# A change to a kernel

A Trainium2 kernel in raw Bass. Each change is traced through the code before it is run; then its result is given, and at the end why.

## The inputs

From the reference program:

~~~python
kernel_name = 'mk_gnn_preln_d1_gnn_r8_00ccca'
_drawn_inputs = setup_inputs
def setup_inputs(seed: int=0):
    np.random.seed(seed)
    _w = jnp.asarray
    def _rec_inputs():
        import jax
        import jax.numpy as jnp
        _gk = jax.random.key(seed)
        x = -0.0003713 + 1 * jax.random.normal(jax.random.fold_in(_gk, 1), (6250, 256), jnp.float32)
        _s = jax.random.randint(jax.random.fold_in(_gk, 2), (50000,), 0, 6250, jnp.int32)
        _d = jax.random.randint(jax.random.fold_in(_gk, 3), (50000,), 0, 6250, jnp.int32)
        _loop = jnp.arange(6250, dtype=jnp.int32)
        src = jnp.concatenate([_s, _d, _loop])
        dst = jnp.concatenate([_d, _s, _loop])
        _o = jnp.argsort(dst, stable=True)
        src = src[_o]
        dst = dst[_o]
        edge_attr_64 = -9.77346e-05 + 0.999888 * jax.random.normal(jax.random.fold_in(_gk, 12), (106250, 64), jnp.float32)
        return (x, src, dst, edge_attr_64)
    x, src, dst, edge_attr_64 = _rec_inputs()
    def _L0_gnn_setup():
        import jax, jax.numpy as jnp
        import numpy as np
        ALPHA = 0.2
        key = jax.random.key(seed)
        ks = jax.random.split(key, 6)
        N, E, F_IN, F_OUT, E_DIM = (6250, 100000, 256, 256, 64)
        h = jax.random.normal(ks[0], (N, F_IN), dtype=jnp.float32)
        e_feat = jax.random.normal(ks[1], (E, E_DIM), dtype=jnp.float32)
        W = jax.random.normal(ks[2], (F_OUT, F_IN), dtype=jnp.float32) * (1.0 / np.sqrt(F_IN))
        A = jax.random.normal(ks[3], (1, 2 * F_OUT + E_DIM), dtype=jnp.float32) * 0.05
        src = jax.random.randint(ks[4], (E,), 0, N, dtype=jnp.int32)
        dst = jax.random.randint(ks[5], (E,), 0, N, dtype=jnp.int32)
        return {'h': h, 'e_feat': e_feat, 'W': W, 'A': A, 'src': src, 'dst': dst}
    _L0_gnn_all = _L0_gnn_setup()
    _L0_gnn_in = {k: v for k, v in _L0_gnn_all.items() if k in ('W', 'A')}
    del _L0_gnn_all
    return {'x': x, 'src': src, 'dst': dst, 'edge_attr_64': edge_attr_64, 'L0_gnn_W': _L0_gnn_in['W'], 'L0_gnn_A': _L0_gnn_in['A']}
def setup_inputs(seed=0):
    import zlib
    import numpy as np
    out = dict(_drawn_inputs(seed))
    spreads = {}
    factors = {}
    for name, (base, spread) in spreads.items():
        noise = np.random.default_rng([zlib.crc32(name.encode()), seed]).standard_normal(out[name].shape)
        drawn = base * np.exp(spread * noise) if base else spread * noise
        out[name] = jnp.asarray(drawn.astype(out[name].dtype))
    for name, factor in factors.items():
        out[name] = (out[name] * factor).astype(out[name].dtype)
    return out
~~~

## The kernel

This version passes the check below. Parts that the changes do not touch are left out, as marked.

~~~python
from contextlib import ExitStack
import concourse.bass as bass
from concourse import mybir
from concourse.alu_op_type import AluOpType as ALU
ACT = mybir.ActivationFunctionType
F32 = mybir.dt.float32
BF16 = mybir.dt.bfloat16
I32 = mybir.dt.int32
I16 = mybir.dt.int16
AX = mybir.AxisListType
SLOPE = 0.2
EPS = 1e-5
BIG = 2.0 ** 100
TINY = 1e-30
UNROLL = 4
HALO = 64
SHARED = 6
PAD_NODE = 10 ** 6
def on_row(table, index_column):
    return dict(in_=table, in_offset=bass.IndirectOffsetOnAxis(ap=index_column, axis=0), out_offset=None)
class Step:
    def __init__(self, c, i=None):
        self.c, self.i = c, i
    def times(self, m, add=0):
        rest = m * self.c + add
        if self.i is None:
            return rest
        assert rest >= 0, "a wait's value stays above zero"
        return UNROLL * m * self.i + rest
    def turns(self, n, d=0):
        rest = (self.c + d) // n
        return rest if self.i is None else UNROLL // n * self.i + rest
    def plus(self, d):
        return Step(self.c + d, self.i)
def wait(engine, semaphore, value):
    if not isinstance(value, int) or value > 0:
        engine.wait_ge(semaphore, value)
def gnn_kernel(nc, x, src, dst, edge_attr, W, A, out):
    N, F = x.shape
    E, FE = edge_attr.shape
    WN = CH = 125
    NW, NC = N // WN, E // CH
    assert N == NW * WN and E == NC * CH and F == 256
    KF = F // 128
    ONE, S, ROW = F, F + 1, F + 2
    NT, GRP = 10, 5
    NS = NW // NT
    NP, ON_PE = 3, 6
    ON_DVE = NT - ON_PE
    NH = 3
    FRONT_P = 112
    assert ON_PE == 2 * NP
    ST = F + 3
    G = NC // NW
    NB = NW + 1
    FRONT = 192
    PADDED = FRONT + CH * (NB * G - 2) + CH + HALO
    BACK = PADDED - FRONT - E
    BACK_ROWS = next(r for r in (16, 15, 14, 13, 12, 11, 10, 9, 8) if BACK % r == 0 and BACK // r + FRONT // 16 <= 256)
    EP = E // CH
# ... lines 61 to 63 left out
    RB = NC // 10
    RB_P = RB // 16 * 16
    dst_pad = nc.dram_tensor("dst_pad", (PADDED,), I32).ap()
    dst16_pad = nc.dram_tensor("dst16_pad", (NB * G * CH,), I16).ap()
    r_pad = nc.dram_tensor("r_pad", (PADDED,), F32).ap()
    table = nc.dram_tensor("node_table", (N, ROW), F32).ap()
    state = nc.dram_tensor("node_state", (N, ST), F32).ap()
    with ExitStack() as top:
        def sb(name, shape, dt, where=top):
            return where.enter_context(nc.sbuf_tensor(name, shape, dt))
        def ps(name, shape, where=top):
            return where.enter_context(nc.psum_tensor(name, shape, F32))
        def sem(name, where=top):
            return where.enter_context(nc.semaphore(name))
        x_all = sb("x_all", [WN, NW, F], F32)
# ... lines 79 to 85 left out
        ae_bc = sb("ae_bc", [WN, FE], F32)
        WT = sb("WT", [128, KF, F], F32)
        ident = sb("ident", [128, 128], F32)
        with ExitStack() as ctx:
# ... lines 90 to 174 left out
            def steps(engine, one):
                for k in range(NS):
                    one(Step(k))
            with nc.Block() as block:
                @block.sync
                def _(sp):
                    def load(k):
                        for j in range(2):
                            t = NT * k + GRP * j
                            done = x_in[k % 2][j]
                            wait(sp, done, 32 * (k // 2))
                            for p, n in ((0, FRONT_P), (FRONT_P, WN - FRONT_P)):
                                sp.dma_start(x_all[p:p + n, t:t + GRP, :], x_tiles[p:p + n, t:t + GRP, :]).then_inc(done, 16)
# ... lines 188 to 239 left out
                    def one(k):
                        h = k.c % NH
                        for j, (t0, t1, ready, value) in enumerate((
                                (0, ON_PE, s_kept, k.times(1, 1)),
                                (ON_PE, NT, dots_made, k.times(2 * ON_DVE, 2 * ON_DVE)))):
                            if k.c == NS - 1 and ready is s_kept:
                                continue
                            wait(pool, ready, value)
                            pool.dma_start(table_tiles[:, bass.ds(k.times(NT, t0), t1 - t0), :],
                                           hs[:, h, t0:t1, :]).then_inc(table_out[h][j], 16)
# ... lines 250 to 283 left out
                    def turn(k, q):
                        wait(pe, h_made, k.times(NT, 2 * q + 2))
                        for t in range(2):
                            for f in range(KF):
                                at = WN * (KF * t + f)
                                mm = nc.tensor.transpose(turn_ps[:, q, at:at + WN],
                                                         hs[:, k.c % NH, 2 * q + t, 128 * f:128 * f + 128],
                                                         ident[0:WN, 0:WN])
                        mm.then_inc(h_turned, 1)
                    def dots(k, q):
                        wait(pe, hT_kept, k.times(NP, q + 1))
                        if q == 0:
                            wait(pe, dots_free, k.times(1, 1))
                        for t in range(2):
                            for f in range(KF):
                                mm = nc.tensor.matmul(dots_ps[:, 2 * q + t, :], hT[:, q, t, f, :], uv_col[:, f, :],
                                                      start=(f == 0), stop=(f == KF - 1))
                        if q == NP - 1:
                            mm.then_inc(dots_done, 1)
                    pe.wait_ge(uv_kept, 1)
                    def turn_rows():
                        pe.wait_ge(wt_kept, 1)
                        pe.wait_ge(uv_bc_kept, 1)
                        for q in range(4):
                            pe.wait_ge(rows_cast[q // 2], 1)
                            for b in range(5):
                                mm = nc.tensor.transpose(turned_rows[q][0:CH, RB * b:RB * b + RB],
                                                         rows_f[:, q // 2, 5 * (q % 2) + b, :], ident[0:RB, 0:RB])
                            mm.then_inc(rows_turned, 1)
                    def one(k):
                        turn(k, 0)
                        turn(k, 1)
                        dots(k, 0)
                        turn(k, 2)
                        dots(k, 1)
                        dots(k, 2)
# ... lines 320 to 326 left out
                def _(act):
# ... lines 328 to 333 left out
                    def root(k):
                        wait(act, var_made, k.times(1, 1))
                        nc.scalar.activation(nt["std"][:], nt["var"][:], ACT.Sqrt).then_inc(std_made, 1)
                    def relu(k, j):
                        h = k.c % 2
                        if j == 0:
                            wait(act, shift_made, k.times(1, 1))
                            for part in range(2):
                                wait(act, table_out[k.c % NH][part], 16 * (k.c // NH))
                        nc.scalar.activation(hs[:, k.c % NH, j, 0:F], x_all[:, bass.ds(k.times(NT, j), 1), :]
                                             .rearrange("p a f -> p (a f)"), ACT.Relu,
                                             bias=shift[:, h, j:j + 1], scale=rstd[:, h, j:j + 1]).then_inc(h_made, 1)
                    def move(k, q):
                        wait(act, h_turned, k.times(NP, q + 1))
                        nc.scalar.copy(hT[:, q].rearrange("p t f n -> p (t f n)"),
                                       turn_ps[:, q, 0:2 * KF * WN]).then_inc(hT_kept, 1)
# ... lines 350 to 373 left out
                    act.wait_ge(wt_turned, 1)
                    nc.scalar.copy(WT[:].rearrange("p a f -> p (a f)"), wt_ps[:]).then_inc(wt_kept, 1)
                    act.sem_inc(dots_free, 1)
                    steps(act, one)
# ... lines 378 to 382 left out
                def _(dve):
                    links = 9
                    def dot(k, j, s):
                        if s == 0:
                            wait(dve, h_made, k.times(NT, ON_PE + j + 1))
                        if 2 * j + s >= 2:
                            wait(dve, dots_made, k.times(2 * ON_DVE, 2 * j + s - 1))
                        kept = dots[:, j:j + 1] if s else hs[:, k.c % NH, ON_PE + j, S:S + 1]
                        nc.vector.tensor_tensor_reduce(junk[:, s, :], hs[:, k.c % NH, ON_PE + j, 0:F], uv_bc[:, s, :],
                                                       1.0, 0.0, ALU.mult, ALU.add, kept).then_inc(dots_made, 1)
                    def edges():
                        dve.wait_ge(rows_kept, 1)
# ... lines 395 to 410 left out
                        for n, (m, a) in enumerate(((-1, -WN), (-1, 0), (1, 1 - WN), (1, 1 - 2 * WN), (-1, 0), (-1, 1))):
                            nc.vector.tensor_scalar(bad[:, n:n + 1], low[:, n:n + 1], float(m), float(a), ALU.mult,
                                                    ALU.add).then_inc(lows, 1)
                        dve.wait_ge(lows, 12)
                        nc.vector.tensor_reduce(bad[:, 6:7], bad[:, 0:6], AX.X, ALU.max).then_inc(bads, 3)
                    def normal(k, dots_of=None):
                        def between(n):
                            if dots_of is not None:
                                dot(dots_of, n // 2, n % 2)
                        h = k.c % 2
                        for j in range(NT):
                            if j % GRP == 0:
                                wait(dve, x_in[h][j // GRP], 32 * k.turns(2, 2))
                            nc.vector.bn_stats(stats[:, j, :], x_all[:, bass.ds(k.times(NT, j), 1), :]
                                               .rearrange("p a f -> p (a f)")).then_inc(stat_done, 1)
                        wait(dve, stat_done, k.times(NT, NT))
                        n = [0]
                        def link(ins):
                            ins().then_inc(chain, 1)
                            n[0] += 1
                            return n[0]
                        def reads(link_number):
                            wait(dve, chain, k.times(links, link_number))
# ... lines 434 to 443 left out
                        nc.vector.tensor_scalar(nt["var"][:], nt["sq_all"][:], 1.0 / F, EPS, ALU.mult,
                                                ALU.add).then_inc(var_made, 1)
                        between(0)
                        between(1)
# ... lines 448 to 462 left out
                        nc.vector.scalar_tensor_tensor(out=shift[:, h], in0=nt["sum"][:], scalar=-0.5,
                                                       in1=rstd[:, h], op0=ALU.mult,
                                                       op1=ALU.mult).then_inc(shift_made, 1)
                        assert n[0] == links
                    nc.vector.memset(line[96:CH, EP:EP + HALO], PAD_NODE).then_inc(line_set, 1)
                    nc.vector.memset(hs[:, :, :, ONE], 1.0).then_inc(hs_set, 1)
                    nc.vector.memset(ones[:], 1.0).then_inc(ones_made, 1)
# ... lines 470 to 477 left out
                    def one(k):
                        wait(dve, dots_moved, k.times(1, 1))
                        if k.c + 1 < NS:
                            normal(k.plus(1), k)
                        for n in range(6 if k.c + 1 < NS else 0, 2 * ON_DVE):
                            dot(k, n // 2, n % 2)
                        wait(dve, dots_made, k.times(2 * ON_DVE, 2 * ON_DVE))
                        nc.vector.tensor_copy(d_all[:, bass.ds(k.times(NT, ON_PE), ON_DVE)],
                                              dots[:]).then_inc(dots_moved, 1)
# ... lines 487 to 495 left out
                    dve.wait_ge(bads, 4)
                    nc.vector.tensor_scalar(flag[:], bad_row[:, 0:1], 0.0, None, ALU.is_gt).then_inc(bads, 1)
                    high, mid, low_part = (d3[:, 1:NW + 1, k] for k in range(3))
                    for n, ins in enumerate((
# ... lines 500 to 509 left out
def sorted_path(nc, g):
    x_all, d3, node_id, iota, ae_bc, WT, ident = (g[k] for k in (
        "x_all", "d3", "node_id", "iota", "ae_bc", "WT", "ident"))
    src_all, rel_all, flag = (g[k] for k in ("src_all", "rel_all", "flag"))
    table, dst_pad, dst16_pad, r_pad = (g[k] for k in ("table", "dst_pad", "dst16_pad", "r_pad"))
    FRONT_P = g["FRONT_P"]
    edge_attr, out = (g[k] for k in ("edge_attr", "out"))
    WN, CH, NW, NC, NB, G, F, FE, KF, ROW, S, FRONT = (g[k] for k in (
        "WN", "CH", "NW", "NC", "NB", "G", "F", "FE", "KF", "ROW", "S", "FRONT"))
    GE = G * CH
    WIDE = CH + 2 * HALO
    LEFT, RIGHT = SHARED + 1, SHARED - 1
    chunk_list = ([(-1, G - RIGHT + b) for b in range(RIGHT)] + [(0, b) for b in range(G)]
                  + [(1, b) for b in range(LEFT)])
    PER_WINDOW = len(chunk_list)
    parts = [range(0, 6), range(6, 12), range(12, 17), range(17, 22), range(22, PER_WINDOW)]
    EARLY = 4
    assert RIGHT + G == 22
    def in_window(w, n):
        kb, b = chunk_list[n]
        if w.i is not None:
            return True
        return 0 <= G * (w.c + kb) - 1 + b < NC
    with ExitStack() as ctx:
        def sb(name, shape, dt):
            return ctx.enter_context(nc.sbuf_tensor(name, shape, dt))
        def ps(name, shape):
            return ctx.enter_context(nc.psum_tensor(name, shape, F32))
        def sem(name):
            return ctx.enter_context(nc.semaphore(name))
        FULL = 128
        rows = sb("gathered_rows", [FULL, UNROLL, G, ROW], F32)
        index = sb("index", [FULL, UNROLL, G], I32)
        ef = sb("ef", [CH, 2, G, FE], F32)
        ef_a = sb("ef_a", [CH, G, FE], F32)
# ... lines 545 to 552 left out
        fall = sb("fall", [G, WIDE - 1], F32)
        cut = sb("cut", [G, 2, WIDE - 1], F32)
        r_wide = sb("r_wide", [G, 2, WIDE], F32)
        fwd = sb("fwd", [G, WIDE], F32)
        bwd = sb("bwd", [G, WIDE], F32)
        top = sb("top", [G, CH], F32)
        both = sb("both", [CH, 2, G], F32)
        leaky = sb("leaky", [CH, 2, G], F32)
        below = sb("below", [CH, G], F32)
        ex = sb("ex", [CH, 2, G], F32)
        rel = sb("rel", [CH, 2, G], F32)
        wts = sb("wts", [CH, PER_WINDOW, WN], F32)
        den = sb("den", [WN, 2], F32)
        agg = sb("agg", [WN, F], F32)
        aggT = sb("aggT", [128, KF, WN], F32)
        o = sb("o", [WN, 2, F], F32)
        acc = ps("acc", [WN, 2, 512])
        z_ps = ps("z_ps", [WN, F])
        aggT_ps = ps("aggT_ps", [128, KF, WN])
        d_ps = ps("d_ps", [CH, 2, 512])
        r_ps = ps("r_ps", [G, CH])
        both_ps = ps("both_ps", [CH, 2, G])
        loaded = [sem(f"loaded{h}") for h in range(2)]
        prepared = sem("prepared")
        index_made = sem("index_made")
        index_cleared = sem("index_cleared")
        gathered = [sem(f"gathered{s}") for s in range(UNROLL)]
        slot_free = sem("slot_free")
        ef_a_made = sem("ef_a_made")
        ee_made = sem("ee_made")
        r_made = sem("r_made")
        r_turned = sem("r_turned")
        r_row_made = sem("r_row_made")
        r_out = [sem(f"r_out{h}") for h in range(2)]
        r_wide_in = [sem(f"r_wide_in{h}") for h in range(2)]
        is_dst_made = sem("is_dst_made")
        d_summed = sem("d_summed")
        d_kept = sem("d_kept")
        fall_made = sem("fall_made")
        scanned = sem("scanned")
        top_made = sem("top_made")
        both_turned = sem("both_turned")
        both_made = sem("both_made")
# ... lines 596 to 604 left out
        aggT_kept = sem("aggT_kept")
        z_made = sem("z_made")
        o_made = sem("o_made")
        stored = [sem(f"stored{h}") for h in range(2)]
        pool_at = sem("pool_at")
        pe_at = sem("pe_at")
        def steps(engine, one):
            turns = (NW - 2) // UNROLL - 1
            for c in range(UNROLL):
                one(Step(c))
            with engine.Fori(0, turns) as i:
                for c in range(UNROLL):
                    one(Step(UNROLL + c, i))
            for c in range(UNROLL + UNROLL * turns, NW + 2):
                one(Step(c))
        def has(k, d, n):
            return k.i is not None or 0 <= k.c + d < n
        def if_sorted(engine, body):
            bad = engine.value_load(flag[0:1, 0:1], min_val=0, max_val=1)
            with engine.If(bad == 0):
                body()
            with engine.Else():
                engine.nop()
        with nc.Block() as block:
            @block.sync
            def _(sp):
                def load(k):
                    h = k.c % 2
                    edges = k.times(GE)
                    wait(sp, prepared, k.times(1, -1))
                    if has(k, 0, NW):
                        for p, n in ((0, FRONT_P), (FRONT_P, CH - FRONT_P)):
                            sp.dma_start(ef[p:p + n, h], edge_attr[bass.ds(edges, GE), :].rearrange(
                                "(g p) c -> p g c", p=CH)[p:p + n]).then_inc(loaded[h], 16)
                    sp.dma_start(dst_bc[:, h], dst16_pad[bass.ds(edges, GE)].partition_broadcast(128)
                                 ).then_inc(loaded[h], 16)
                    sp.dma_start(dst_wide[:, h], wide_rows(dst_pad, k)).then_inc(loaded[h], 16)
                def wide_rows(padded, k):
                    at = padded[bass.ds(k.times(GE, FRONT - CH - HALO), (G - 1) * CH + WIDE)]
                    return bass.AP(tensor=at.tensor, offset=at.offset, ap=[[CH, G], [1, WIDE]])
                def one(k):
# ... lines 646 to 648 left out
                    if has(k, 0, NB):
                        wait(sp, both_turned, k.times(1, -1))
                        wait(sp, r_out[h], 16 * k.turns(2, 2) if has(k, 0, NW) else 0)
                        if not has(k, 0, NW):
                            sp.wait_ge(r_out[1 - h], 16 * k.turns(2, 1))
                        sp.dma_start(r_wide[:, h], wide_rows(r_pad, k)).then_inc(r_wide_in[h], 16)
                    if has(k, -2, NW):
                        w = k.plus(-2)
                        wait(sp, o_made, k.times(1, -1))
                        for p, n in ((0, FRONT_P), (FRONT_P, WN - FRONT_P)):
                            sp.dma_start(out[bass.ds(w.times(WN, p), n), :], o[p:p + n, h]).then_inc(stored[h], 16)
                def body():
                    load(Step(0))
                    load(Step(1))
                    steps(sp, one)
                    sp.wait_ge(stored[0], 32 * ((NW + 1) // 2))
                    sp.wait_ge(stored[1], 32 * (NW // 2))
                if_sorted(sp, body)
            @block.gpsimd
            def _(pool):
                def one(k):
                    s = k.c % UNROLL
                    if not has(k, 0, NW):
                        return
                    wait(pool, slot_free, k.times(1, 1))
                    wait(pool, index_made, k.times(1, 1))
                    pool.sem_inc(pool_at, 1)
                    for j in range(G):
                        pool.indirect_dma_start(out=rows[:, s, j, :],
                                                **on_row(table, index[:, s, j:j + 1])).then_inc(gathered[s], 16)
                def body():
                    nc.gpsimd.memset(index[:], 0).then_inc(index_cleared, 1)
                    pool.sem_inc(slot_free, UNROLL)
                    steps(pool, one)
                if_sorted(pool, body)
            @block.tensor
            def _(pe):
                def targets(k):
# ... lines 687 to 690 left out
                    for b in here:
# ... lines 692 to 697 left out
                        for n, (one_hot, w) in enumerate(hot):
                            mm = nc.tensor.matmul(d_ps[:, h, 3 * b:3 * b + 3], one_hot, d3_now[:, h, w, :],
                                                  start=(n == 0), stop=(n == len(hot) - 1))
                    mm.then_inc(d_summed, 1)
                def sums(w, part):
                    mine = [n for n in parts[part] if in_window(w, n)]
                    if mine:
                        wait(pe, wts_made, w.times(5, part))
                    first = next(n for n in range(PER_WINDOW) if in_window(w, n))
                    last = max(n for n in range(PER_WINDOW) if in_window(w, n))
                    for n in mine:
                        kb, b = chunk_list[n]
                        chunk = G * (w.c + kb) - 1 + b
                        mm = nc.tensor.matmul(acc[:, w.c % 2, 0:F + 1], wts[:, n, :],
                                              rows[0:CH, chunk // G % UNROLL, chunk % G, 0:F + 1],
                                              start=(n == first), stop=(n == last))
                    if mine:
                        mm.then_inc(wts_used, 1)
                    if part == 0 and mine:
                        pe.wait_ge(wts_used, w.times(5, 0))
                        pe.sem_inc(slot_free, 1)
                def one(k):
                    w = k.plus(-1)
                    if has(k, 0, NW):
                        wait(pe, r_made, k.times(1, 1))
                        wait(pe, r_row_made, k.times(1))
                        nc.tensor.transpose(r_ps[:], r[:, k.c % 2, :], ident[0:CH, 0:CH]).then_inc(r_turned, 1)
                    if has(k, -1, NW):
                        wait(pe, agg_made, k.times(1, -2))
                        sums(w, 0)
                    if has(k, -2, NW):
                        wait(pe, agg_made, k.times(1, -1))
                        wait(pe, aggT_kept, k.times(1, -2))
                        for c in range(KF):
                            mm = nc.tensor.transpose(aggT_ps[:, c, :], agg[:, 128 * c:128 * c + 128],
                                                     ident[0:WN, 0:WN])
                        mm.then_inc(agg_turned, 1)
                    if has(k, -1, NW):
                        sums(w, 1)
                    if has(k, -2, NW):
                        wait(pe, aggT_kept, k.times(1, -1))
                        wait(pe, o_made, k.times(1, -2))
                        for c in range(KF):
                            mm = nc.tensor.matmul(z_ps[:], aggT[:, c, :], WT[:, c, :], start=(c == 0),
                                                  stop=(c == KF - 1))
                        mm.then_inc(z_made, 1)
                    if has(k, 1, NB):
                        targets(k.plus(1))
                    late = 2 if k.i is not None or k.c < NB - 2 else 3
                    if has(k, -1, NW) and late == 3:
                        sums(w, 2)
                    if has(k, 0, NB):
                        wait(pe, top_made, k.times(1, 1))
                        wait(pe, both_made, k.times(1))
                        pe.sem_inc(pe_at, 1)
                        nc.tensor.transpose(both_ps[:, 0, :], r_wide[:, k.c % 2, HALO:HALO + CH], ident[0:G, 0:G])
                        nc.tensor.transpose(both_ps[:, 1, :], top[:], ident[0:G, 0:G]).then_inc(both_turned, 1)
                    if has(k, -1, NW):
                        for part in range(late, 5):
                            sums(w, part)
                def body():
                    targets(Step(0))
                    steps(pe, one)
                if_sorted(pe, body)
            @block.scalar
            def _(act):
                def indices(k):
                    nc.scalar.copy(index[0:CH, k.c % UNROLL, :], src_all[:, bass.ds(k.times(G), G)]).then_inc(index_made, 1)
                def one(k):
                    h = k.c % 2
                    if has(k, 2, NW):
                        indices(k.plus(2))
                    if has(k, 0, NW):
                        wait(act, r_turned, k.times(1, 1))
                        wait(act, r_out[h], 16 * k.turns(2))
                        nc.scalar.copy(r_row[:, h, :], r_ps[:]).then_inc(r_row_made, 1)
                        wait(act, r_row_made, k.times(1, 1))
                        act.dma_start(r_pad[bass.ds(k.times(GE, FRONT), GE)].rearrange("(g p) -> g p", p=CH),
                                      r_row[:, h, :]).then_inc(r_out[h], 16)
                    if has(k, -2, NW):
# ... lines 778 to 780 left out
                        wait(act, agg_turned, k.times(1, -1))
                        wait(act, z_made, k.times(1, -2))
                        nc.scalar.copy(aggT[:].rearrange("p k n -> p (k n)"),
                                       aggT_ps[:].rearrange("p k n -> p (k n)")).then_inc(aggT_kept, 1)
# ... lines 785 to 787 left out
                def body():
                    act.wait_ge(index_cleared, 1)
                    indices(Step(0))
                    indices(Step(1))
                    steps(act, one)
                if_sorted(act, body)
            @block.vector
            def _(dve):
                def prepare(k):
                    h = k.c % 2
                    n_loads = 4
                    if has(k, 0, NW):
                        dve.wait_ge(loaded[h], 16 * n_loads * k.turns(2, 2) if k.i is None
                                    else 16 * n_loads * k.turns(2, 2))
                    else:
                        dve.wait_ge(loaded[h], 16 * (n_loads * k.turns(2) + 2))
                    wait(dve, d_summed, k.times(1))
                    for to, of, w in ((slice(0, GE), slice(0, GE), 1),
                                      (slice(GE, GE + LEFT * CH), slice(0, LEFT * CH), 0),
                                      (slice(GE + LEFT * CH, None), slice(GE - RIGHT * CH, GE), 2)):
                        nc.vector.tensor_scalar(is_dst[:, to], dst_bc[0:WN, h, of],
                                                node_id[:, bass.ds(k.times(1, w), 1)], None, ALU.is_equal)
                    nc.vector.tensor_copy(d3_now[:, h], d3[:, bass.ds(k.times(1), 3), :]).then_inc(is_dst_made, 1)
                    wait(dve, fall_made, k.times(2))
                    nc.vector.tensor_tensor(fall[:], dst_wide[:, h, 0:WIDE - 1], dst_wide[:, h, 1:WIDE],
                                            ALU.subtract).then_inc(fall_made, 1)
                    if has(k, 0, NW):
                        nc.vector.tensor_tensor(ef_a[:], ef[:, h], ae_bc[:].unsqueeze(1).broadcast_to([CH, G, FE]),
                                                ALU.mult).then_inc(ef_a_made, 1)
                    dve.wait_ge(fall_made, k.times(2, 1))
                    nc.vector.tensor_scalar(cut[:, h, :], fall[:], BIG, None, ALU.mult).then_inc(fall_made, 1)
                    if has(k, 0, NW):
                        dve.wait_ge(ef_a_made, k.times(1, 1))
                        nc.vector.tensor_reduce(ee[:, h, :], ef_a[:], AX.X, ALU.add).then_inc(ee_made, 1)
                    dve.wait_ge(fall_made, k.times(2, 2))
                    dve.sem_inc(prepared, 1)
                def weights(w, part):
                    mine = [n for n in parts[part] if in_window(w, n)]
                    if not mine:
                        return
                    wait(dve, wts_used, w.times(5, part - 5) if w.i is not None or w.c else 0)
                    for n in mine:
                        kb, b = chunk_list[n]
                        h = (w.c + kb) % 2
                        at = WN * (1 - kb)
                        ins = nc.vector.tensor_scalar(wts[:, n, :], iota[:, at:at + WN], rel[:, h, b:b + 1],
                                                      ex[:, h, b:b + 1], ALU.is_equal, ALU.mult)
                    ins.then_inc(wts_made, 1)
                def one(k):
                    h = k.c % 2
                    if has(k, 0, NW):
                        s = k.c % UNROLL
                        dve.wait_ge(gathered[s], 16 * G * k.turns(UNROLL, UNROLL))
                        dve.wait_ge(ee_made, k.times(1, 1))
                        nc.vector.tensor_tensor(r[:, h, :], rows[0:CH, s, :, S], ee[:, h, :], ALU.add).then_inc(r_made, 1)
                    if has(k, -2, NW):
                        dve.wait_ge(wts_used, k.times(5, -6))
                        nc.vector.tensor_scalar(den[:, 0:1], acc[:, h, F:F + 1], TINY, None, ALU.max).then_inc(den_made, 1)
                        dve.wait_ge(den_made, k.times(2, -3))
                        nc.vector.reciprocal(den[:, 1:2], den[:, 0:1]).then_inc(den_made, 1)
                    if has(k, 1, NB):
                        prepare(k.plus(1))
                    if has(k, 0, NB):
                        dve.wait_ge(d_summed, k.times(1, 1))
                        nc.vector.tensor_reduce(d_dst[:], d_ps[:, h, 0:3 * G].rearrange("p (g c) -> p g c", c=3), AX.X, ALU.add).then_inc(d_kept, 1)
                        wait(dve, wts_made, k.times(5, -2))
                        nc.vector.tensor_copy(rel[:, h, :], rel_all[:, bass.ds(k.times(G), G)]).then_inc(rel_kept, 1)
                    if has(k, -2, NW):
                        dve.wait_ge(z_made, k.times(1, -1))
                        wait(dve, stored[h], 32 * k.turns(2, -2))
                        nc.vector.tensor_tensor(o[:, h, :], z_ps[:], x_all[:, bass.ds(k.times(1, -2), 1), :]
                                                .rearrange("p a f -> p (a f)"), ALU.add).then_inc(o_made, 1)
                    if has(k, 0, NB):
                        dve.wait_ge(r_wide_in[h], 16 * k.turns(2, 2))
                        nc.vector.tensor_tensor_scan(fwd[:, 1:HALO + CH], cut[:, h, 0:HALO + CH - 1],
                                                     r_wide[:, h, 1:HALO + CH], -BIG, ALU.add, ALU.max)
                        nc.vector.tensor_tensor_scan(bwd[:, WIDE - 2:HALO - 1:-1], cut[:, h, WIDE - 2:HALO - 1:-1],
                                                     r_wide[:, h, WIDE - 2:HALO - 1:-1], -BIG, ALU.add,
                                                     ALU.max).then_inc(scanned, 1)
                        dve.wait_ge(scanned, k.times(1, 1))
                        nc.vector.tensor_tensor(top[:], fwd[:, HALO:HALO + CH], bwd[:, HALO:HALO + CH],
                                                ALU.max).then_inc(top_made, 1)
                        dve.wait_ge(both_turned, k.times(1, 1))
                        dve.wait_ge(d_kept, k.times(1, 1))
                        nc.vector.tensor_tensor(both[:], both_ps[:], d_dst[:].unsqueeze(1).broadcast_to([CH, 2, G]),
                                                ALU.add).then_inc(both_made, 1)
                        dve.wait_ge(both_made, k.times(1, 1))
                        nc.vector.scalar_tensor_tensor(out=leaky[:], in0=both[:], scalar=SLOPE, in1=both[:],
                                                       op0=ALU.mult, op1=ALU.max).then_inc(leaky_made, 1)
                        dve.wait_ge(leaky_made, k.times(1, 1))
                        nc.vector.tensor_tensor(below[:], leaky[:, 0], leaky[:, 1], ALU.subtract).then_inc(below_made, 1)
                        dve.wait_ge(ex_made, k.times(1, 1))
                        dve.wait_ge(rel_kept, k.times(1, 1))
                    if has(k, -1, NW):
                        weights(k.plus(-1), EARLY)
                    if has(k, 0, NW):
                        for part in range(EARLY):
                            weights(k, part)
                def body():
                    prepare(Step(0))
                    steps(dve, one)
                if_sorted(dve, body)
def general_path(nc, g):
    x_all, d_all, ae_bc, WT, ident, flag = (g[k] for k in ("x_all", "d_all", "ae_bc", "WT", "ident", "flag"))
    table, state, src, dst, edge_attr, out = (g[k] for k in ("table", "state", "src", "dst", "edge_attr", "out"))
    S, WN, CH, NW, NC, F, FE, KF, ROW, ST, N = (g[k] for k in ("S", "WN", "CH", "NW", "NC", "F", "FE", "KF", "ROW", "ST", "N"))
    DEN, MAX, DCOL = F, F + 1, F + 2
    with ExitStack() as ctx:
        def sb(name, shape, dt):
            return ctx.enter_context(nc.sbuf_tensor(name, shape, dt))
        def ps(name, shape):
            return ctx.enter_context(nc.psum_tensor(name, shape, F32))
        def sem(name):
            return ctx.enter_context(nc.semaphore(name))
# ... lines 902 to 906 left out
        ef = sb("g_ef", [CH, FE], F32)
# ... lines 908 to 927 left out
        aggT = sb("g_aggT", [128, KF, WN], F32)
        ob = sb("g_ob", [WN, F], F32)
        aggT_ps = ps("g_aggT_ps", [128, KF, WN])
        z_ps = ps("g_z_ps", [WN, F])
        made = sem("g_made")
        first_out = sem("g_first_out")
        loaded = sem("g_loaded")
# ... lines 935 to 948 left out
        aggT_kept = sem("g_aggT_kept")
        z_made = sem("g_z_made")
# ... lines 951 to 953 left out
        stored = sem("g_stored")
        chunk_ops = 14
        def if_unsorted(engine, body):
            bad = engine.value_load(flag[0:1, 0:1], min_val=0, max_val=1)
            with engine.If(bad == 1):
                body()
            with engine.Else():
                engine.nop()
        with nc.Block() as block:
            @block.sync
            def _(sp):
                def body():
                    sp.sem_inc(first_out, 16)
                    with sp.Fori(0, 5) as b:
                        sp.wait_ge(first_ready, b + 1)
                        sp.dma_start(state.rearrange("(t p) f -> p t f", p=WN)[:, bass.ds(10 * b, 10), :],
                                     first[:]).then_inc(first_out, 16)
                    sp.wait_ge(first_out, 16 * 6)
                    def load(c):
                        sp.dma_start(si[:], src[bass.ds(CH * c, CH)].rearrange("(p a) -> p a", a=1)).then_inc(loaded, 16)
                        sp.dma_start(di[:], dst[bass.ds(CH * c, CH)].rearrange("(p a) -> p a", a=1)).then_inc(loaded, 16)
                        sp.dma_start(ef[:], edge_attr[bass.ds(CH * c, CH), :]).then_inc(loaded, 16)
                    load(0)
                    with sp.Fori(1, NC) as c:
                        sp.wait_ge(scattered, 16 * c)
                        load(c)
                    sp.sem_inc(stored, 16)
                    sp.sem_inc(ob_made, 1)
                    sp.wait_ge(scattered, 16 * NC)
                    with sp.Fori(0, NW) as w:
                        sp.wait_ge(ob_made, w + 1)
                        sp.dma_start(st[:], state[bass.ds(WN * w, WN), :]).then_inc(state_in, 16)
                        sp.wait_ge(ob_made, w + 2)
                        sp.dma_start(out[bass.ds(WN * w, WN), :], ob[:]).then_inc(stored, 16)
                    sp.wait_ge(stored, 16 * NW + 16)
                if_unsorted(sp, body)
            @block.gpsimd
            def _(pool):
                def body():
                    nc.gpsimd.memset(later[:], 1.0).then_inc(made, 1)
                    pool.wait_ge(made, 1)
                    nc.gpsimd.affine_select(out=later[:], in_=later[:], compare_op=ALU.is_gt, fill=0.0, base=0,
                                            pattern=[[1, CH]], channel_multiplier=-1).then_inc(made, 1)
                    pool.wait_ge(first_out, 16 * 6)
                    with pool.Fori(0, NC) as c:
                        pool.wait_ge(loaded, 48 * c + 48)
                        pool.sem_inc(pool_at, 1)
                        pool.indirect_dma_start(out=hg[:], **on_row(table, si[:])).then_inc(gathered, 16)
                        pool.indirect_dma_start(out=sg[:], **on_row(state, di[:])).then_inc(gathered, 16)
                        pool.wait_ge(new_state, 4 * c + 4)
                        pool.sem_inc(pool_at, 1)
                        pool.indirect_dma_start(out=state, out_offset=bass.IndirectOffsetOnAxis(ap=so[:], axis=0),
                                                in_=sn[:], in_offset=None, bounds_check=N - 1,
                                                oob_is_err=False).then_inc(scattered, 16)
                if_unsorted(pool, body)
            @block.tensor
            def _(pe):
                def body():
                    with pe.Fori(0, NC) as c:
                        pe.wait_ge(rep_made, 2 * c + 2)
                        for s in range(2):
                            mm = nc.tensor.transpose(row_ps[:, s, :], rep[:, s, :], ident[0:CH, 0:CH])
                        mm.then_inc(rows_turned, 1)
                        pe.wait_ge(wt_made, c + 1)
                        nc.tensor.matmul(sum_ps[:], wt[:], hg[:, 0:F + 1], start=True, stop=True).then_inc(summed, 1)
                    with pe.Fori(0, NW) as w:
                        pe.wait_ge(agg_made, w + 1)
                        for k in range(KF):
                            mm = nc.tensor.transpose(aggT_ps[:, k, :], agg[:, 128 * k:128 * k + 128], ident[0:WN, 0:WN])
                        mm.then_inc(agg_turned, 1)
                        pe.wait_ge(aggT_kept, w + 1)
                        for k in range(KF):
                            mm = nc.tensor.matmul(z_ps[:], aggT[:, k, :], WT[:, k, :], start=(k == 0), stop=(k == KF - 1))
                        mm.then_inc(z_made, 1)
                if_unsorted(pe, body)
            @block.scalar
            def _(act):
                def body():
                    with act.Fori(0, NC) as c:
                        act.wait_ge(arg_made, 2 * c + 2)
                        nc.scalar.activation(ex[:], arg[:], ACT.Exp).then_inc(ex_made, 1)
                    with act.Fori(0, NW) as w:
                        act.wait_ge(agg_turned, w + 1)
                        nc.scalar.copy(aggT[:].rearrange("p k n -> p (k n)"),
                                       aggT_ps[:].rearrange("p k n -> p (k n)")).then_inc(aggT_kept, 1)
                if_unsorted(act, body)
            @block.vector
            def _(dve):
                def body():
                    nc.vector.memset(ones[:], 1.0).then_inc(v, 1)
                    nc.vector.memset(first[:], 0.0).then_inc(v, 1)
                    dve.wait_ge(v, 2)
                    nc.vector.memset(first[:, :, MAX], -BIG).then_inc(v, 1)
                    dve.wait_ge(v, 3)
                    dve.wait_ge(made, 2)
                    with dve.Fori(0, 5) as b:
                        dve.wait_ge(first_out, 16 * b + 16)
                        nc.vector.tensor_copy(first[:, :, DCOL], d_all[:, bass.ds(10 * b, 10)]).then_inc(first_ready, 1)
                    with dve.Fori(0, NC) as c:
                        n = [3]
                        def then(ins):
                            n[0] += 1
                            ins.then_inc(v, 1)
                            dve.wait_ge(v, chunk_ops * c + n[0])
                        dstf, ee, r, lg, l, mx, m_new, twice = (col[:, i:i + 1] for i in range(8))
                        dve.wait_ge(loaded, 48 * c + 48)
                        dve.wait_ge(gathered, 32 * c + 32)
                        then(nc.vector.tensor_copy(dstf, di[:]))
# ... lines 1062 to 1064 left out
                        then(nc.vector.scalar_tensor_tensor(out=l, in0=lg, scalar=SLOPE, in1=lg, op0=ALU.mult,
                                                            op1=ALU.max))
                        nc.vector.tensor_scalar(rep[:, 0, :], ones[:], dstf, None, ALU.mult).then_inc(rep_made, 1)
                        nc.vector.tensor_scalar(rep[:, 1, :], ones[:], l, None, ALU.mult).then_inc(rep_made, 1)
                        dve.wait_ge(rows_turned, c + 1)
                        then(nc.vector.tensor_copy(row[:], row_ps[:]))
# ... lines 1071 to 1079 left out
                        nc.vector.scalar_tensor_tensor(out=so[:], in0=twice, scalar=float(2 * N), in1=dstf,
                                                       op0=ALU.mult, op1=ALU.add).then_inc(new_state, 1)
                        nc.vector.tensor_copy(sn[:, MAX:MAX + 1], m_new).then_inc(new_state, 1)
                        nc.vector.tensor_copy(sn[:, DCOL:DCOL + 1], sg[:, DCOL:DCOL + 1]).then_inc(new_state, 1)
# ... lines 1084 to 1103 left out
def kernel(x, src, dst, edge_attr_64, L0_gnn_W, L0_gnn_A):
# ... lines 1105 to 1110 left out
    for name, a in given.items():
        a = np.ascontiguousarray(a)
        arrays[f"in_{name}"] = a
        aps[name] = nc.dram_tensor(f"in_{name}", a.shape, mybir.dt.from_np(a.dtype), kind="ExternalInput").ap()
    aps["out"] = nc.dram_tensor("out", tuple(x.shape), F32, kind="ExternalOutput").ap()
# ... lines 1116 to 1118 left out
~~~

## The check

Each version is built for the chip and then run in the instruction-level simulator with its race detector on. The run must end, and the outputs must be finite and agree with the reference within bounds. A version can fail by a data race, a semaphore race, a deadlock, NaN or inf, wrong values, a read of memory that it has not written, or a refusal by the build. The simulator fills memory that was never written with NaN and refuses most reads of bytes that still belong to an earlier tile.

## Change 1, to the kernel above

~~~diff
--- before.py
+++ after.py
@@ -734,6 +734,12 @@
                         mm.then_inc(agg_turned, 1)
                     if has(k, -1, NW):
                         sums(w, 1)
+                    if has(k, 0, NB):
+                        wait(pe, top_made, k.times(1, 1))
+                        wait(pe, both_made, k.times(1))
+                        pe.sem_inc(pe_at, 1)
+                        nc.tensor.transpose(both_ps[:, 0, :], r_wide[:, k.c % 2, HALO:HALO + CH], ident[0:G, 0:G])
+                        nc.tensor.transpose(both_ps[:, 1, :], top[:], ident[0:G, 0:G]).then_inc(both_turned, 1)
                     if has(k, -2, NW):
                         wait(pe, aggT_kept, k.times(1, -1))
                         wait(pe, o_made, k.times(1, -2))
@@ -746,12 +752,6 @@
                     late = 2 if k.i is not None or k.c < NB - 2 else 3
                     if has(k, -1, NW) and late == 3:
                         sums(w, 2)
-                    if has(k, 0, NB):
-                        wait(pe, top_made, k.times(1, 1))
-                        wait(pe, both_made, k.times(1))
-                        pe.sem_inc(pe_at, 1)
-                        nc.tensor.transpose(both_ps[:, 0, :], r_wide[:, k.c % 2, HALO:HALO + CH], ident[0:G, 0:G])
-                        nc.tensor.transpose(both_ps[:, 1, :], top[:], ident[0:G, 0:G]).then_inc(both_turned, 1)
                     if has(k, -1, NW):
                         for part in range(late, 5):
                             sums(w, part)
@@ -797,8 +797,7 @@
                     h = k.c % 2
                     n_loads = 4
                     if has(k, 0, NW):
-                        dve.wait_ge(loaded[h], 16 * n_loads * k.turns(2, 2) if k.i is None
-                                    else 16 * n_loads * k.turns(2, 2))
+                        dve.wait_ge(loaded[h], 16 * n_loads * k.turns(2, 2))
                     else:
                         dve.wait_ge(loaded[h], 16 * (n_loads * k.turns(2) + 2))
                     wait(dve, d_summed, k.times(1))
@@ -811,12 +810,13 @@
                     wait(dve, fall_made, k.times(2))
                     nc.vector.tensor_tensor(fall[:], dst_wide[:, h, 0:WIDE - 1], dst_wide[:, h, 1:WIDE],
                                             ALU.subtract).then_inc(fall_made, 1)
+                    dve.wait_ge(fall_made, k.times(2, 1))
+                    nc.vector.tensor_scalar(cut[:, h, :], fall[:], BIG, None, ALU.mult).then_inc(fall_made, 1)
+                def edge_terms(k):
+                    h = k.c % 2
                     if has(k, 0, NW):
                         nc.vector.tensor_tensor(ef_a[:], ef[:, h], ae_bc[:].unsqueeze(1).broadcast_to([CH, G, FE]),
                                                 ALU.mult).then_inc(ef_a_made, 1)
-                    dve.wait_ge(fall_made, k.times(2, 1))
-                    nc.vector.tensor_scalar(cut[:, h, :], fall[:], BIG, None, ALU.mult).then_inc(fall_made, 1)
-                    if has(k, 0, NW):
                         dve.wait_ge(ef_a_made, k.times(1, 1))
                         nc.vector.tensor_reduce(ee[:, h, :], ef_a[:], AX.X, ALU.add).then_inc(ee_made, 1)
                     dve.wait_ge(fall_made, k.times(2, 2))
@@ -852,13 +852,9 @@
                         nc.vector.tensor_reduce(d_dst[:], d_ps[:, h, 0:3 * G].rearrange("p (g c) -> p g c", c=3), AX.X, ALU.add).then_inc(d_kept, 1)
                         wait(dve, wts_made, k.times(5, -2))
                         nc.vector.tensor_copy(rel[:, h, :], rel_all[:, bass.ds(k.times(G), G)]).then_inc(rel_kept, 1)
-                    if has(k, -2, NW):
-                        dve.wait_ge(z_made, k.times(1, -1))
-                        wait(dve, stored[h], 32 * k.turns(2, -2))
-                        nc.vector.tensor_tensor(o[:, h, :], z_ps[:], x_all[:, bass.ds(k.times(1, -2), 1), :]
-                                                .rearrange("p a f -> p (a f)"), ALU.add).then_inc(o_made, 1)
                     if has(k, 0, NB):
                         dve.wait_ge(r_wide_in[h], 16 * k.turns(2, 2))
+                        dve.wait_ge(fall_made, k.times(2, 2))
                         nc.vector.tensor_tensor_scan(fwd[:, 1:HALO + CH], cut[:, h, 0:HALO + CH - 1],
                                                      r_wide[:, h, 1:HALO + CH], -BIG, ALU.add, ALU.max)
                         nc.vector.tensor_tensor_scan(bwd[:, WIDE - 2:HALO - 1:-1], cut[:, h, WIDE - 2:HALO - 1:-1],
@@ -880,11 +876,19 @@
                         dve.wait_ge(rel_kept, k.times(1, 1))
                     if has(k, -1, NW):
                         weights(k.plus(-1), EARLY)
+                    if has(k, -2, NW):
+                        dve.wait_ge(z_made, k.times(1, -1))
+                        wait(dve, stored[h], 32 * k.turns(2, -2))
+                        nc.vector.tensor_tensor(o[:, h, :], z_ps[:], x_all[:, bass.ds(k.times(1, -2), 1), :]
+                                                .rearrange("p a f -> p (a f)"), ALU.add).then_inc(o_made, 1)
                     if has(k, 0, NW):
                         for part in range(EARLY):
                             weights(k, part)
+                    if has(k, 1, NB):
+                        edge_terms(k.plus(1))
                 def body():
                     prepare(Step(0))
+                    edge_terms(Step(0))
                     steps(dve, one)
                 if_sorted(dve, body)
 def general_path(nc, g):
~~~

### Trace

1. The hunks, in order.
 - PE `one(k)`: the `both_ps` transposes (waits `top_made`, `both_made`; inc `both_turned`) go from after `targets` to after `sums(w, 1)`, ahead of the `z_ps` matmuls.
 - `prepare`: a conditional whose arms were equal becomes one expression on `loaded[h]`.
 - `prepare` now ends after `cut`. New `edge_terms` holds `ef_a`, `ee`, the last `fall_made` wait and the `prepared` increment.
 - DVE `one(k)`: the `o` add (`z_made`, `stored`) moves from before the scans to after `weights(k-1, EARLY)`. A `fall_made` wait precedes the scans. `edge_terms(k+1)` closes the step.
 - `body`: `edge_terms(Step(0))` is added.

2. Constants: NW = 50, G = 17, NB = 51, NC = 850, and steps run k = 0..51. Window 0 has no member in part 0 (n = 0..4 have kb = -1, n = 5 is chunk -1), so it contributes four to `wts_used` and `wts_made`, and later windows five.

3. Can PE block at the earlier transposes? They need `top_made >= k+1` from DVE step k. Before `top`, DVE waits on `gathered`, `ee_made`, `wts_used >= 5k-6`, `loaded`, `d_summed >= k+1` and `r_wide_in`. `d_summed` k+1 comes from `targets(k)`, issued in PE step k-1. `r_wide_in` comes from SP after ACT's `r_row`, which of PE step k needs only the r transpose at its head. The old `z_made` wait ahead of the scans would have closed a cycle with this PE order; it has moved behind `top`, `both` and `ex_made`. No cycle here.

4. Can DVE block at the moved `o`? It wants `z_made >= k-1`. At k = 2 that is 1. PE reaches z after `both_turned`, and z waits `aggT_kept >= 1` and `o_made >= 0`. ACT's copy needs `agg_turned >= 1`, given before `both`. At k = 20 z needs `o_made >= 18`, supplied by DVE step 19. At k = 51 the NB blocks vanish and z, then `o`, remain. ACT lines 785-787 are left out; the printed aggT copy precedes them in that body, so a wait there cannot hold it back.

5. Do the later weights still progress? `weights(k, part)` waits `5k + part - 5`, which by step 2 means `sums(k-1, part)` has finished. Parts 2 and 3 follow z and `targets(k+1)` on PE. `targets` depends on `prepare(k+1)`, already issued on DVE, so these come through. `sums(k-1, 4)` needs `weights(k-1, 4)`, which precedes `o`. At k = 49 `late` is 3 and part 2 still sits after `targets`: the same order.

6. Is `prepared` too late for SP? `load(j)` waits `prepared >= j-1`. Body loads 0 and 1; the in-step call is in the unseen lines 646-648. If it is `load(k+2)`, SP step k needs `edge_terms(k)`, at the end of DVE step k-1. That step uses r_wide from SP step k-1 and no later SP work. `prepare(k+1)` in DVE step k uses the load of SP step k-1. The chain runs forward.

7. Are `ef` and `dst_wide` protected? `edge_terms(k)` waits `ef_a_made >= k+1` and `fall_made >= 2k+2` before incrementing `prepared`, so their readers have completed. `prepare(k)` already waited for `loaded[h]`, covering `ef`. For k = 50, `has(k, 0, NW)` is false: no `ef` work, `fall_made` 102, increment kept.

8. Does r see `ee`? `edge_terms(0)` runs in body; `edge_terms(k+1)` ends step k, and step k+1 opens with `ee_made >= k+2`. Here `ee[h]` alternates, and its former reader, r of step k-1, lies earlier on DVE than the `ef_a` multiply, so the `ef_a_made` wait just before the `ee` reduce covers it.

9. Does the scan see `cut[:, h]`? It was written by `prepare(k)` one step before; the new wait `2k+2` names exactly that pair. `prepare(k+1)` writes the other half. Only DVE increments `fall_made`, in order, so no ambiguous wait.

10. PSUM: the transposes can now overlap ACT's copy of `aggT_ps`, and DVE's `both_ps` read can overlap the z matmuls. The Trainium skill makes two engines in one bank and quadrant a collision. Rounded to banks the six tensors take 2+1+1+2+1+1 = 8, exactly the space; `d_ps` placed directly after the 1000-byte `aggT_ps` would split its matmul outputs over banks, so alignment appears to hold. Then these are separate banks, and `first_mm` clearing stays inside `both_ps`.

11. Data of the transposes: `r_wide` is covered through DVE's `r_wide_in` wait and `top_made`; overwriting `both_ps` by `both_made >= k`; `z_ps` by `o_made >= k-2`; `o[h]` by `stored[h]`. SP's next r_wide load still needs `both_turned`.

12. Nothing found fails. The riskiest access is the `both_ps` transpose alongside the `aggT_ps` copy, closed by separate banks; the likely cycle is closed by moving `o` behind `both`. The forecast is a pass.

Verdict before the run: it passes the check (chance of passing: 88 in 100).

### Result

The version passed the check. It also gave the right result on a Trainium2 chip.

## Why change 1 passed

A near version failed with a data race:

~~~text
PsumBankConflict: PSUM bank conflict (core 0): PE WRITE(z_bank) and the earlier DVE READ(z_bank) both use PSUM bank 2, partitions 0-31, and nothing orders them: the earlier instruction is DVE instruction #316 and engine PE is only synchronized with DVE instructions through #310.
Prior Instruction I-2995 : DVE TensorTensor out=[dt.float32@ef_a_set:[[1088, 125], [1, 1088]]] in=[dt.float32@ef_set+1088:[[2176, 125], [1, 1088]], dt.float32@z_bank_set+256:[[512, 125], [0, 17], [1, 64]]] op=AluOpType.mult  update:S[ef_a_made]++1
[cut]
~~~

From that version to this one (the hunks that bear on the fault; 3 others are left out):

~~~diff
--- before.py
+++ after.py
@@ -568,6 +568,5 @@
         o = sb("o", [WN, 2, F], F32)
         acc = ps("acc", [WN, 2, 512])
-        z_bank = ps("z_bank", [WN, 512])
-        z_ps, ae_ps = z_bank[:, 0:F], z_bank[:, F:F + FE]
+        z_ps = ps("z_ps", [WN, F])
         aggT_ps = ps("aggT_ps", [128, KF, WN])
         d_ps = ps("d_ps", [CH, 2, 512])
@@ -737,9 +735,15 @@
                     if has(k, -1, NW):
                         sums(w, 1)
+                    if has(k, 0, NB):
+                        wait(pe, top_made, k.times(1, 1))
+                        wait(pe, both_made, k.times(1))
+                        pe.sem_inc(pe_at, 1)
+                        nc.tensor.transpose(both_ps[:, 0, :], r_wide[:, k.c % 2, HALO:HALO + CH], ident[0:G, 0:G])
+                        nc.tensor.transpose(both_ps[:, 1, :], top[:], ident[0:G, 0:G]).then_inc(both_turned, 1)
                     if has(k, -2, NW):
                         wait(pe, aggT_kept, k.times(1, -1))
                         wait(pe, o_made, k.times(1, -2))
                         for c in range(KF):
-                            mm = nc.tensor.matmul(z_ps, aggT[:, c, :], WT[:, c, :], start=(c == 0),
+                            mm = nc.tensor.matmul(z_ps[:], aggT[:, c, :], WT[:, c, :], start=(c == 0),
                                                   stop=(c == KF - 1))
                         mm.then_inc(z_made, 1)
@@ -814,10 +811,11 @@
                     nc.vector.tensor_tensor(fall[:], dst_wide[:, h, 0:WIDE - 1], dst_wide[:, h, 1:WIDE],
                                             ALU.subtract).then_inc(fall_made, 1)
-                    if has(k, 0, NW):
-                        nc.vector.tensor_tensor(ef_a[:], ef[:, h], ae_ps.unsqueeze(1).broadcast_to([CH, G, FE]),
-                                                ALU.mult).then_inc(ef_a_made, 1)
                     dve.wait_ge(fall_made, k.times(2, 1))
                     nc.vector.tensor_scalar(cut[:, h, :], fall[:], BIG, None, ALU.mult).then_inc(fall_made, 1)
+                def edge_terms(k):
+                    h = k.c % 2
                     if has(k, 0, NW):
+                        nc.vector.tensor_tensor(ef_a[:], ef[:, h], ae_bc[:].unsqueeze(1).broadcast_to([CH, G, FE]),
+                                                ALU.mult).then_inc(ef_a_made, 1)
                         dve.wait_ge(ef_a_made, k.times(1, 1))
                         nc.vector.tensor_reduce(ee[:, h, :], ef_a[:], AX.X, ALU.add).then_inc(ee_made, 1)
@@ -855,11 +853,7 @@
                         wait(dve, wts_made, k.times(5, -2))
                         nc.vector.tensor_copy(rel[:, h, :], rel_all[:, bass.ds(k.times(G), G)]).then_inc(rel_kept, 1)
-                    if has(k, -2, NW):
-                        dve.wait_ge(z_made, k.times(1, -1))
-                        wait(dve, stored[h], 32 * k.turns(2, -2))
-                        nc.vector.tensor_tensor(o[:, h, :], z_ps, x_all[:, bass.ds(k.times(1, -2), 1), :]
-                                                .rearrange("p a f -> p (a f)"), ALU.add).then_inc(o_made, 1)
                     if has(k, 0, NB):
                         dve.wait_ge(r_wide_in[h], 16 * k.turns(2, 2))
+                        dve.wait_ge(fall_made, k.times(2, 2))
                         nc.vector.tensor_tensor_scan(fwd[:, 1:HALO + CH], cut[:, h, 0:HALO + CH - 1],
                                                      r_wide[:, h, 1:HALO + CH], -BIG, ALU.add, ALU.max)
@@ -883,11 +877,17 @@
                     if has(k, -1, NW):
                         weights(k.plus(-1), EARLY)
+                    if has(k, -2, NW):
+                        dve.wait_ge(z_made, k.times(1, -1))
+                        wait(dve, stored[h], 32 * k.turns(2, -2))
+                        nc.vector.tensor_tensor(o[:, h, :], z_ps[:], x_all[:, bass.ds(k.times(1, -2), 1), :]
+                                                .rearrange("p a f -> p (a f)"), ALU.add).then_inc(o_made, 1)
                     if has(k, 0, NW):
                         for part in range(EARLY):
                             weights(k, part)
+                    if has(k, 1, NB):
+                        edge_terms(k.plus(1))
                 def body():
-                    nc.vector.tensor_copy(ae_ps, ae_bc[:]).then_inc(ae_kept, 1)
-                    dve.wait_ge(ae_kept, 1)
                     prepare(Step(0))
+                    edge_terms(Step(0))
                     steps(dve, one)
                 if_sorted(dve, body)
~~~

The easiest place to break was the ordering around `z_ps`. `o` moves behind the scans and PE meets its transposes before z. PE still issues `wait(pe, o_made, k.times(1, -2))` before z: `o` of step k-1 is the (k-2)th increment, so the last read of `z_ps` is over. That read is the only one, since `edge_terms` takes `ae_bc[:]` from SBUF.

The near version put `ae_ps` in columns of `z_bank` beside `z_ps`. Its `ef_a` multiply read `ae_ps` in `prepare(k+1)`, after the `o` of the step before, so `o_made` says nothing about that read. The message names it: DVE #316 reads `z_bank+256`, PE writes `z_bank`, PE synchronised only through #310. Which trip it was is not printed. The rule is a skill page's and the message's: different engines on one PSUM bank and partition quadrant must be ordered, even at disjoint columns. The printed kernel already had `ae_bc` and a separate `z_ps`.

Progress holds because `o` now sits behind `top` and `both`; left ahead of the scans it would wait on a z that PE issues only after transposes needing `top_made` (not run).

The trace in hindsight. The forecast was right. Steps 3, 4 and 11 carry it: no cycle, and `z_ps` is guarded by `o_made >= k-2`.

Step 10 is false in "would split its matmul outputs over banks". Those outputs are 12 bytes each, 204 bytes per half. From byte 1000 they end at 1204, below 2048; with everything packed, `d_ps` starts at 2024 in its bank and the third output begins exactly at 2048. Neither layout splits one, so bank separation was not proved. The clean run settles, for the checker, that no unordered pair shares a bank.

Step 4's "a wait there cannot hold it back" covers the same step only; ACT lines 778-780 and 785-787 are left out. Step 6 guessed `load(k+2)`. The run settles both doubts about progress.

To carry over. When a change reorders PE and DVE work around a PSUM bank, list every reader in that bank, other columns included, and check that the semaphore PE waits on before writing comes after each of those reads.
